# A change to a kernel

A Trainium2 kernel in Tile for eight cores. Each change is traced through the code before it is run; then its result is given, and at the end why.

## The inputs

From the reference program:

~~~python
kernel_name = 'mk_decoder_preln_d1_seqx_r4_e54141'
~~~

The reference program's inputs, by name, type and shape, before any split over the cores:

~~~text
x: bfloat16 [2, 512, 1024]
ctx_4096: bfloat16 [2, 1024, 1024]
L0_attn_Wq: bfloat16 [1024, 1024]
L0_attn_Wk: bfloat16 [1024, 256]
L0_attn_Wv: bfloat16 [1024, 256]
L0_attn_Wo: bfloat16 [1024, 1024]
L0_xattn_x1_scale: bfloat16 [1]
L0_xattn_x1_zp: bfloat16 [1]
L0_xattn_x2_scale: bfloat16 [1]
L0_xattn_x2_zp: bfloat16 [1]
L0_ffn_weight: bfloat16 [1024, 1024]
L0_ffn_bias: bfloat16 [1024]
~~~

## The kernel

This version passes the check below. Parts that the changes do not touch are left out, as marked.

~~~python
import ml_dtypes
import numpy as np
import concourse.bass as bass
import concourse.tile as tile
from concourse import mybir
from concourse.libnrt import (
    PhysicalAddress,
    get_dma_mask_from_physical,
    logical_to_physical_core_id,
)
F32 = mybir.dt.float32
BF16 = mybir.dt.bfloat16
FP16 = mybir.dt.float16
I32 = mybir.dt.int32
I16 = mybir.dt.int16
U8 = mybir.dt.uint8
ALU = mybir.AluOpType
ACTF = mybir.ActivationFunctionType
AX = mybir.AxisListType
ENG = mybir.EngineType
T = 512
D = 1024
NT = 4
KT = 8
HD = 32
P = 128
EPS = 1e-5
CHUNKS = (256, 256, 256, 256)
PIECES = ((0, 0, 512), (1, 0, 256), (1, 256, 256))
PIECES2 = ((0, 0, 256), (0, 256, 256), (1, 0, 256), (1, 256, 256))
SM_SCALE = 1.0 / float(np.sqrt(np.float32(HD)))
NORM2 = 72.0 * float(np.sqrt(HD))
def input_shard_spec():
    return {
        "x": ("core_a", None, None),
        "ctx_4096": ("core_a", ("core_b", "hbm"), None),
        "L0_attn_Wq": (None, ("core_b", "hbm")),
        "L0_attn_Wk": (None, ("core_b", "hbm")),
        "L0_attn_Wv": (None, ("core_b", "hbm")),
        "L0_ffn_weight": (("core_a", "core_b", "hbm"), None),
    }
def _rope_tables():
    inv = 1.0 / 500000.0 ** (np.arange(0, HD, 2, dtype=np.float32) / np.float32(HD))
    f = np.einsum("i,j->ij", np.arange(T, dtype=np.float32), inv.astype(np.float32))
    cos, sin = np.cos(f), np.sin(f)
    tab = np.concatenate([cos, cos, -sin, sin], axis=1).astype(np.float16)
    return np.ascontiguousarray(tab.reshape(NT, P, 2 * HD).transpose(1, 0, 2))
class _Peer:
    def __init__(self, arm):
        self.rank = arm.logical % 8
        self.base = arm.logical - self.rank
        self.node = arm.node_id_4
        self.phys = arm.pa.phys
    def to(self, r):
        ph = logical_to_physical_core_id(self.base + r, self.node, trn_type="TRN2")
        pa = PhysicalAddress.from_phys(ph)
        return pa.rid, pa.pnc, get_dma_mask_from_physical(self.phys, ph)
def _take(mask, taken, n):
    out = 0
    for e in range(16):
        if n and (mask & ~taken) >> e & 1:
            out |= 1 << e
            n -= 1
    assert n == 0
    return out
def kernel(tc: tile.TileContext, ins: dict, outs: list) -> None:
# ... lines 67 to 74 left out
    with (
        tc.tile_pool(name="per", bufs=1) as per,
        tc.tile_pool(name="wk", bufs=2) as wk,
    ):
        x_sb = per.tile([P, NT, D], BF16, name="x_sb")
        wqkv = per.tile([P, KT, 384], BF16, name="wqkv")
        wkv = per.tile([P, 2, KT, 64], BF16, name="wkv")
        wo = per.tile([P, KT, D], BF16, name="wo")
        craw = per.tile([P, 2, D], BF16, name="craw")
        cu8 = per.tile([P, 2, D], U8, name="cu8")
        cq = per.tile([P, 4, 2, D], FP16, name="cq")
        cqu = per.tile([P, 4, 2, D], U8, name="cqu")
        nrm = per.tile([P, NT, 10], F32, name="nrm")
        wf = per.tile([P, D], BF16, name="wf")
        wfi = per.tile([P, D], I16, name="wfi")
        wfh = per.tile([P, D], FP16, name="wfh")
        wfT = per.tile([P, KT, P], FP16, name="wfT")
        wfA = per.tile([P, 8, KT, P], FP16, name="wfA")
        bias_b = per.tile([P, D], BF16, name="bias_b")
        bias_q = per.tile([P, D], I16, name="bias_q")
        xres = per.tile([P, D], BF16, name="xres")
        rope = per.tile([P, NT, 2 * HD], FP16, name="rope")
        ident_b = per.tile([P, P], BF16, name="ident_b")
        ident_h = per.tile([P, P], FP16, name="ident_h")
        sc4 = per.tile([P, 4], BF16, name="sc4")
        sc = per.tile([P, 8], F32, name="sc")
        ones_b = per.tile([P, P], BF16, name="ones_b")
        ncs = per.tile([P, 384], F32, name="ncs")
        eps_t = per.tile([P, 1], F32, name="eps_t")
        mvo = per.tile([P, 2], F32, name="mvo")
        mvs = per.tile([P, NT, 2], F32, name="mvs")
        rss = per.tile([P, NT], F32, name="rss")
        cst = per.tile([P, 2], F32, name="cst")
        vaug = per.tile([P, NT, 2, HD + 1], BF16, name="vaug")
        qkT = per.tile([P, 4, NT, P], BF16, name="qkT")
        ctxS = per.tile([P, NT, 2, P], BF16, name="ctxS")
        ctxR = per.tile([P, 4, 2, P], BF16, name="ctxR")
        x1 = per.tile([P, D], F32, name="x1")
        x2 = per.tile([P, D], F32, name="x2")
        xh = per.tile([P, D], FP16, name="xh")
        xc = per.tile([P, D], F32, name="xc")
        qT = per.tile([P, KT, P], FP16, name="qT")
        gath = [per.tile([P, 8, n], BF16, name=f"gath{i}") for i, n in enumerate(CHUNKS)]
        dum = per.tile([P, T], BF16, name="dum")
        def ld_x(t):
            nc.sync.dma_start(out=x_sb[:, t, :], in_=x_d[t * P : (t + 1) * P, :])
# ... lines 121 to 131 left out
        nc.scalar.dma_start(out=rope[:], in_=rope_d[:, :, :])
        for i, nm in enumerate(("x1_scale", "x1_zp", "x2_scale", "x2_zp")):
            nc.gpsimd.dma_start(
                out=sc4[:, i : i + 1], in_=ins["L0_xattn_" + nm][:].partition_broadcast(P)
            )
        nc.scalar.preload_act_table_set("natural_log_exp_and_others")
        nc.vector.memset(eps_t[:], EPS)
        nc.vector.memset(cst[:, 0:1], float(np.log(256.0)))
        nc.vector.memset(cst[:, 1:2], -127.5 / 256.0)
        nc.vector.memset(dum[:], 0.0)
        nc.vector.memset(ones_b[:], 1.0)
        nc.vector.memset(vaug[:], 1.0)
        def prep_scalars():
            nc.vector.reciprocal(sc[:, 7:8], sc4[:, 0:1])
            nc.vector.reciprocal(sc[:, 2:3], sc4[:, 2:3])
            nc.gpsimd.tensor_scalar(sc[:, 1:2], sc4[:, 1:2], 1024.0, None, ALU.add)
            nc.gpsimd.tensor_copy(sc[:, 3:4], sc4[:, 3:4])
            nc.gpsimd.tensor_tensor(sc[:, 4:5], sc4[:, 0:1], sc4[:, 2:3], ALU.mult)
            nc.gpsimd.tensor_scalar(sc[:, 5:6], sc[:, 1:2], -1.0, None, ALU.mult)
            nc.gpsimd.tensor_scalar(sc[:, 6:7], sc4[:, 3:4], -1.0, None, ALU.mult)
            nc.scalar.activation(sc[:, 0:1], sc[:, 7:8], ACTF.Ln)
        def ln_stats(srcs):
            st = wk.tile([P, len(srcs), 6], F32, name="bnst", bufs=4)
            for i, s in enumerate(srcs):
                nc.vector.bn_stats(st[:, i, :], s)
            mv = wk.tile([P, 2], F32, name="mv", bufs=4)
            nc.vector.bn_aggr(mv[:], st[:])
            rs = wk.tile([P, 1], F32, name="rs", bufs=4)
            nc.scalar.activation(rs[:], mv[:, 1:2], ACTF.Ln, bias=eps_t[:])
            nc.scalar.activation(rs[:], rs[:], ACTF.Exp, scale=-0.5)
            return mv, rs
        with tc.collective(
            replica_groups=[list(range(8))],
            shared_outs=[mvs[:], wfA[:], ctxR[:], cqu[:]] + [g[:] for g in gath],
            sems=12,
        ) as cc:
            s_wf, s_ctx = cc.sems[0], cc.sems[1]
            s_cq = cc.sems[2]
            s_st = cc.sems[3]
            s_out = cc.sems[4:12]
            def tile_attention(ps):
                sq = wk.tile([P, NT, 10, HD], BF16, name="sq", bufs=1)
                full_t, cs_t, rp_t = {}, {}, {}
                mv0 = wk.tile([P, 2], F32, name="mv0", bufs=1)
                rs0 = wk.tile([P, 1], F32, name="rs0", bufs=1)
                mean_t = [mv0[:, 0:1]] + [mvs[:, t, 0:1] for t in range(1, NT)]
                rs_t = [rs0[:]] + [rss[:, t : t + 1] for t in range(1, NT)]
                tp_t, xT_t, mm_t, qk_t, pt_t, pv_t, cx_t = {}, {}, {}, {}, {}, {}, {}
                def warm(n):
                    wt = ps.tile([P, 384], F32, name="mm", bufs=1)
                    for _ in range(n):
                        nc.tensor.matmul(
                            wt[:], lhsT=dum[:, 0:P], rhs=dum[:, 0:384], start=True, stop=True
                        )
                def stats(x, mv):
                    st = wk.tile([P, 2, 6], F32, name="bnst", bufs=2)
                    for i in range(2):
                        nc.vector.bn_stats(st[:, i, :], x[:, 512 * i : 512 * i + 512])
                    nc.vector.bn_aggr(mv, st[:])
                def rstd_x(mv, rs):
                    nc.scalar.activation(rs, mv, ACTF.Ln, bias=eps_t[:])
                    nc.scalar.activation(rs, rs, ACTF.Exp, scale=-0.5)
                def peers(sem, src, dst):
                    for arm in tc.SwitchCoreId([ENG.Pool], n=256):
                        me = _Peer(arm)
# ... lines 197 to 210 left out
                def stat_send():
                    peers(s_st, mvo[:], lambda r: mvs[:, r, :])
                    for late in (craw, wo):
                        nc.gpsimd.memset(late[:, :, 0:1], 0.0)
                    for late in (wf, bias_b):
                        nc.gpsimd.memset(late[:, 0:1], 0.0)
                    nc.sync.dma_start(out=craw[:], in_=c_d.rearrange("(k p) n -> p k n", p=P))
                    nc.sync.dma_start(out=wf[:], in_=wf_d[:, :])
                    nc.sync.dma_start(out=wo[:], in_=wo_d[:, :].rearrange("(k p) n -> p k n", p=P))
                    nc.sync.dma_start(out=bias_b[:], in_=bias_d[:].partition_broadcast(P))
                    cc.wait_inc(s_st, 16, acquire=[mvs[:]])
                def trans(t):
                    xv = x_sb[:, t, :].rearrange("p (a k) -> p k a", k=KT)
                    xT_t[t] = wk.tile([P, KT, P], BF16, name="xT", bufs=3)
                    tp_t[t] = ps.tile([P, KT, P], BF16, name="tp", bufs=2)
                    for k in range(KT):
                        nc.tensor.transpose(tp_t[t][:, k, :], xv[:, k, :], ident_b[:])
                def trans_ev(t):
                    nc.scalar.copy(xT_t[t][:], tp_t[t][:])
                def colsum(c0, c1):
                    if c0 == 0:
                        cs_t[0] = ps.tile([P, 2, T], F32, name="s", bufs=2)
                    for k in range(KT):
                        w = wqkv[:, k, 0:256] if c0 == 0 else wkv[:, :, k, :]
                        nc.tensor.matmul(
                            cs_t[0][:, 0, c0:c1], lhsT=ones_b[:], rhs=w,
                            start=(k == 0), stop=(k == KT - 1),
                        )
                def colsum_ev():
                    nc.scalar.mul(ncs[:], cs_t[0][:, 0, 0:384], -1.0)
                def qkv_0():
                    mm_t[0] = ps.tile([P, 384], F32, name="mm", bufs=1)
                    for k in range(KT):
                        nc.tensor.matmul(
                            mm_t[0][:, 0:256], lhsT=xT_t[0][:, k, :], rhs=wqkv[:, k, 0:256],
                            start=(k == 0), stop=(k == KT - 1),
                        )
                def qkv_0b():
                    for k in range(KT):
                        nc.tensor.matmul(
                            mm_t[0][:, 256:384], lhsT=xT_t[0][:, k, :], rhs=wkv[:, :, k, :],
                            start=(k == 0), stop=(k == KT - 1),
                        )
                def qkv(t, k0=0, k1=KT):
                    if k0 == 0:
                        mm_t[t] = ps.tile([P, 384], F32, name="pv" if t % 2 else "mm", bufs=1)
                    for k in range(k0, k1):
                        nc.tensor.matmul(
                            mm_t[t][:], lhsT=xT_t[t][:, k, :], rhs=wqkv[:, k, :],
                            start=(k == 0), stop=(k == KT - 1),
                        )
                def evac(t):
                    qk_t[t] = wk.tile([P, 384], BF16, name="qk")
                    nc.vector.scalar_tensor_tensor(
                        qk_t[t][:], ncs[:], mean_t[t], mm_t[t][:], ALU.mult, ALU.add
                    )
                def scale_v(t):
                    nc.gpsimd.tensor_scalar(
                        vaug[:, t, :, 0:HD], qk_t[t][:, 320:384].rearrange("p (g d) -> p g d", g=2),
                        rs_t[t], None, ALU.mult,
                    )
                def scale_rope(t):
                    rp_t[t] = wk.tile([P, 2 * HD], BF16, name="rp", bufs=4)
                    nc.gpsimd.tensor_scalar(rp_t[t][:], rope[:, t, :], rs_t[t], None, ALU.mult)
                def norm_sq(t):
                    raw = qk_t[t][:]
                    nc.vector.tensor_tensor(sq[:, t, :, :], raw, raw, ALU.mult)
                def norm_sum(t):
                    nc.vector.tensor_reduce(nrm[:, t, :], sq[:, t, :, :], AX.X, ALU.add)
                def ropes(t):
                    qk = qk_t[t][:, 0:320].rearrange("p (a b c) -> p a b c", b=2, c=16)
                    cosb = rp_t[t][:, 0:HD].unsqueeze(1).to_broadcast([P, 10, HD])
                    r1 = wk.tile([P, 10, HD], BF16, name="r1")
                    r2 = wk.tile([P, 10, 2, 16], BF16, name="r2")
                    nc.vector.tensor_tensor(
                        r1[:], qk.rearrange("p a b c -> p a (b c)"), cosb, ALU.mult
                    )
                    for hf in range(2):
                        sb = rp_t[t][:, HD + 16 * hf : HD + 16 * hf + 16]
                        sb = sb.unsqueeze(1).to_broadcast([P, 10, 16])
                        nc.vector.tensor_tensor(r2[:, :, hf, :], qk[:, :, 1 - hf, :], sb, ALU.mult)
                    qr = wk.tile([P, 10, HD], BF16, name="qr", bufs=4)
                    nc.vector.tensor_tensor(
                        qr[:], r1[:], r2[:].rearrange("p a b c -> p a (b c)"), ALU.add
                    )
                    qk_t[t] = qr
                def qtrans(t):
                    tq = ps.tile([P, 4, P], BF16, name="tp", bufs=2)
                    for i in range(4):
                        if i < 2:
                            nc.tensor.transpose(
                                tq[:, i, :],
                                qk_t[t][:, 4 * i : 4 * i + 4, :].rearrange("p h d -> p (h d)"), ident_b[:],
                            )
                        else:
                            for c in range(0, P, HD):
                                nc.tensor.transpose(
                                    tq[c : c + HD, i, :], qk_t[t][:, 6 + i, :], ident_b[:],
                                    tile_position=(0, c),
                                )
                    nc.vector.tensor_copy(qkT[:, :, t, :], tq[:])
                def scores(t, j, last=False):
                    g, hh = divmod(j, 2)
                    w = (t + 1) * P
                    s = ps.tile([P, 2, T], F32, name="s", bufs=2)
                    for i in range(t + 1):
                        for h2 in range(2):
                            r = 32 * (2 * hh + h2)
                            nc.tensor.matmul(
                                s[:, h2, i * P : (i + 1) * P],
                                lhsT=qkT[r : r + 32, 2 + g, i, :],
                                rhs=qkT[r : r + 32, g, t, :],
                                start=True, stop=True, tile_position=(r, 0),
                            )
                    pt = wk.tile([P, 2, T], BF16, name="pt", bufs=14)
                    if last:
                        nc.scalar.activation(pt[:, :, w - P : w], s[:, :, w - P : w], ACTF.Exp, scale=SM_SCALE)
                        nc.scalar.activation(pt[:, :, 0 : w - P], s[:, :, 0 : w - P], ACTF.Exp, scale=SM_SCALE)
                    else:
                        nc.scalar.activation(pt[:, :, 0:w], s[:, :, 0:w], ACTF.Exp, scale=SM_SCALE)
                    pt_t[t, j] = pt
                def select(t, j):
                    dg = pt_t[t, j][:, :, t * P : (t + 1) * P]
                    nc.gpsimd.affine_select(
                        dg, dg, pattern=[[0, 2], [1, P]], compare_op=ALU.is_ge, fill=0.0,
                        base=0, channel_multiplier=-1,
                    )
                def values(t, j, d=0):
                    g, hh = divmod(j, 2)
                    def pv_tile(bank):
                        full = ps.tile([P, T], F32, name=bank, bufs=1)
                        full_t[t, g] = full_t[t, 1] = full
                        return full[:, 0 : 8 * (HD + 1)].rearrange("p (h c) -> p h c", h=8)
                    if j == 0:
                        bank = "pv" if t % 2 else "mm"
                        pv_t[t, 0] = pv_t[t, 1] = pv_tile(bank)
                    if (t, j) == (NT - 1, 2):
                        pv_t[t, 1] = ps.tile([P, 2, T], F32, name="s", bufs=2)[
                            :, 0, 0 : 8 * (HD + 1)
                        ].rearrange("p (h c) -> p h c", h=8)
                    for _ in range(d):
                        nc.tensor.matmul(
                            full_t[t, g][:, 8 * (HD + 1) :], lhsT=dum[:, 0:P],
                            rhs=dum[:, 8 * (HD + 1) :], start=True, stop=True,
                        )
                    for h2 in range(2):
                        for i in range(t + 1):
                            nc.tensor.matmul(
                                pv_t[t, g][:, 2 * j + h2, :],
                                lhsT=pt_t[t, j][:, h2, i * P : (i + 1) * P],
                                rhs=vaug[:, i, g, :],
                                start=(i == 0), stop=(i == t),
                            )
                def context(t, gs=(0, 2)):
                    g0, g1 = gs
                    pv = pv_t[t, g0][:, 4 * g0 : 4 * g1, :]
                    rl = wk.tile([P, 8], F32, name="rl", bufs=3)
                    rl = rl[:, 4 * g0 : 4 * g1]
                    nc.vector.reciprocal(rl.unsqueeze(2), pv[:, :, HD : HD + 1])
                    if t not in cx_t:
                        cx_t[t] = wk.tile([P, 2, P], BF16, name="cx")
                    nc.vector.tensor_tensor(
                        cx_t[t][:, g0:g1, :].rearrange("p g (h d) -> p (g h) d", d=HD),
                        pv[:, :, 0:HD], rl.unsqueeze(2).to_broadcast([P, 4 * (g1 - g0), HD]), ALU.mult,
                    )
                def context_t(t, gs=(0, 2)):
                    g0, g1 = gs
                    tcx = ps.tile([P, 2, P], BF16, name="tp", bufs=2)
                    for g in range(g0, g1):
                        nc.tensor.transpose(tcx[:, g, :], cx_t[t][:, g, :], ident_b[:])
                    nc.vector.tensor_copy(ctxS[:, t, g0:g1, :], tcx[:, g0:g1, :])
                def in_range():
                    g1 = wk.tile([P, NT * 10], BF16, name="g1")
                    nc.vector.tensor_scalar(
                        g1[:], nrm[:].rearrange("p t h -> p (t h)"), NORM2, None, ALU.is_le
                    )
                    return g1
                def count_ok(g1):
                    cnt = ps.tile([1, NT * 10], F32, name="tp", bufs=2)
                    nc.tensor.matmul(cnt[:], lhsT=ones_b[:, 0:1], rhs=g1[:], start=True, stop=True)
                    return cnt
                def count(cnt):
                    ok = wk.tile([1, 1], I32, name="ok")
                    with nc.allow_low_precision("counts up to 5120"):
                        nc.vector.tensor_reduce(ok[:], cnt[:], AX.X, ALU.add)
                    return ok
                def exact_attention():
                    mask = per.tile([P, NT, T], BF16, name="mask")
# ... lines 399 to 404 left out
                    with tc.For_i(0, 2 * NT) as m:
                        g, t = (m >> 2) & 1, m & 3
                        q = wk.tile([P, 1, P], BF16, name="qx")
                        k = wk.tile([P, 1, NT, P], BF16, name="kx")
                        v = wk.tile([P, NT, 1, HD + 1], BF16, name="vx")
# ... lines 410 to 412 left out
                        pv = ps.tile([P, 4, HD + 1], F32, name="pv", bufs=1)
                        for hh in range(2):
                            s = ps.tile([P, 2, T], F32, name="s", bufs=2)
# ... lines 416 to 422 left out
                            sm = wk.tile([P, 2, T], F32, name="sm", bufs=1)
                            mk = mask[:, bass.ds(t, 1), :]
                            nm = wk.tile([P, 2], F32, name="nmax")
# ... lines 426 to 431 left out
                            pe = wk.tile([P, 2, T], BF16, name="pe", bufs=1)
                            tp = ps.tile([P, 2, NT, P], BF16, name="tp", bufs=2)
# ... lines 434 to 441 left out
                            pT = wk.tile([P, 2, NT, P], BF16, name="pT", bufs=1)
# ... lines 443 to 450 left out
                        rl = wk.tile([P, 4], F32, name="rlx")
                        nc.vector.reciprocal(rl[:].unsqueeze(2), pv[:, :, HD : HD + 1])
                        cx = wk.tile([P, 4, HD], BF16, name="cxx")
# ... lines 454 to 456 left out
                        tcx = ps.tile([P, P], BF16, name="tp", bufs=2)
# ... lines 458 to 462 left out
                def ffn_bias():
                    nc.gpsimd.tensor_scalar(bias_q[:], bias_b[:], 256.0, 0.0, ALU.mult, ALU.add)
                def ffn_weight():
                    nc.vector.tensor_scalar(wfi[:], wf[:], 256.0, 0.0, ALU.mult, ALU.add)
                def ffn_weight_h():
                    nc.vector.tensor_copy(wfh[:], wfi[:])
                def ctx_quant(k):
                    nc.gpsimd.tensor_scalar(
                        cu8[:, k, :], craw[:, k, :], sc[:, 2:3], sc[:, 3:4], ALU.mult, ALU.add
                    )
                def ctx_send():
                    peers(
                        s_cq, cu8[:].rearrange("p k n -> p (k n)"),
                        lambda r: cqu[:, r, :, :].rearrange("p k n -> p (k n)"),
                    )
                    cc.wait_inc(s_cq, 16, acquire=[cqu[:]])
                def sc2(t, j, last=False):
                    scores(t, j)
                    scores(t, j + 1, last)
                def sel2(t, j):
                    select(t, j)
                    select(t, j + 1)
                def val2(t, j, d=0):
                    values(t, j, d)
                    values(t, j + 1, d)
                def norms(t):
                    norm_sq(t)
                    norm_sum(t)
# ... lines 491 to 508 left out
                evac(0)
                scale_v(0)
                trans(1)
                trans_ev(1)
                ropes(0)
                trans(2)
                rstd_x(mvs[:, :, 1], rss[:])
                trans_ev(2)
                prep_scalars()
                for t in range(1, NT):
                    scale_rope(t)
                qkv(1, 0, 2)
                qtrans(0)
                qkv(1, 2, 5)
                sc2(0, 0)
                qkv(1, 5, 8)
                evac(1)
                trans(3)
                trans_ev(3)
                ctx_quant(0)
                scale_v(1)
                ropes(1)
                qkv(2, 0, 3)
                sc2(0, 2)
                qkv(2, 3, 5)
                ffn_weight()
                qtrans(1)
                qkv(2, 5, 8)
                evac(2)
                sel2(0, 0)
                sel2(0, 2)
                scale_v(2)
                ctx_quant(1)
                sc2(1, 0)
                qkv(3, 0, 3)
                ropes(2)
                scores(1, 2)
                qkv(3, 3, 5)
                scores(1, 3)
                qtrans(2)
                qkv(3, 5, 8)
                evac(3)
                scale_v(3)
# ... lines 552 to 555 left out
                sel2(1, 2)
                val2(0, 0, 1)
                val2(0, 2, 1)
                qtrans(3)
                scores(2, 2)
                val2(1, 0, 1)
                scores(2, 3)
                sel2(2, 0)
                sel2(2, 2)
                context(0)
                val2(1, 2, 1)
                scores(3, 0)
                norms(0)
                norms(1)
                ffn_weight_h()
                context(1)
                val2(2, 0, 1)
                scores(3, 1)
                norms(2)
                norms(3)
                g1 = in_range()
                sel2(3, 0)
                context_t(0)
                val2(2, 2, 1)
                scores(3, 2)
                context(2)
                context_t(1)
                scores(3, 3, True)
                sel2(3, 2)
                cnt = count_ok(g1)
                values(3, 0)
                ok = count(cnt)
                values(3, 1)
                context_t(2)
                context(3, (0, 1))
                ok = nc.values_load(
                    ok[0:1, 0:1], engines=[ENG.PE, ENG.Activation, ENG.DVE, ENG.Pool, ENG.SP],
                    min_val=0, max_val=P * NT * 10,
                )
                values(3, 2)
                values(3, 3)
                context(3, (1, 2))
                context_t(3, (0, 1))
                context_t(3, (1, 2))
                with tc.If(ok < P * NT * 10):
                    exact_attention()
                ffn_bias()
            with (
                tc.tile_pool(name="psA", bufs=1, space=bass.MemoryType.PSUM) as ps,
                tc.manual_schedule(engines={ENG.PE, ENG.Activation, ENG.DVE, ENG.Pool}),
            ):
                tile_attention(ps)
            for arm in tc.SwitchCoreId([ENG.Pool], n=256):
                me = _Peer(arm)
                half = me.rank - me.rank % 4
                taken, trs = 0, []
                for j in range(4):
                    rid, pnc, mask = me.to(half + j)
                    m = _take(mask, taken, 4)
                    taken |= m
                    trs.append(
                        bass.RemoteDMATransfer(
                            dma_engine_mask=m,
                            srcs=[ctxS[:, j, :, :].rearrange("p g q -> p (g q)")],
                            dsts=[
                                bass.Dst(
                                    ctxR[:, me.rank % 4, :, :].rearrange("p g q -> p (g q)"),
                                    rid=rid, pnc=pnc, write_sem=s_ctx.sem,
                                )
                            ],
                        )
                    )
                cc.remote_dma_fused(trs)
            cc.wait_inc(s_ctx, 16, acquire=[ctxR[:]])
            def rstd(st, bias):
                mv = wk.tile([P, 2], F32, name="mv", bufs=4)
                nc.vector.bn_aggr(mv[:], st[:])
                rs = wk.tile([P, 1], F32, name="rs", bufs=4)
                nc.scalar.activation(rs[:], mv[:, 1:2], ACTF.Ln, bias=eps_t[:])
                nc.scalar.activation(rs[:], rs[:], ACTF.Exp, scale=-0.5, bias=bias)
                return mv[:, 0:1], rs
            with (
                tc.tile_pool(name="psB", bufs=1, space=bass.MemoryType.PSUM, reuse_waits="tile") as ps,
                tc.manual_schedule(engines={ENG.PE, ENG.Activation, ENG.DVE, ENG.Pool}),
            ):
                def warm(n):
                    wt = ps.tile([P, T], F32, name="wt", bufs=1)
                    for _ in range(n):
                        nc.tensor.matmul(wt[:], lhsT=dum[:, 0:P], rhs=dum[:], start=True, stop=True)
                def cols(k):
                    return slice(k[0] * P, k[1] * P)
                def transposes(src, k, tag):
                    tq = ps.tile([P, k[1] - k[0], P], FP16, name=tag, bufs=2 if tag == "tp" else 1)
                    for i in range(k[0], k[1]):
                        nc.tensor.transpose(tq[:, i - k[0], :], src[:, i * P : (i + 1) * P], ident_h[:])
                    return tq
                K0, K1, K2 = (0, 2), (2, 5), (5, 8)
                tw = ps.tile([P, KT, P], FP16, name="tp", bufs=2)
                for k in range(KT):
                    nc.tensor.transpose(tw[:, k, :], wfh[:, k * P : (k + 1) * P], ident_h[:])
                nc.scalar.copy(wfT[:], tw[:])
                inc = cc.remote_dma_broadcast_einops(
                    wfA[:].rearrange("p r k o -> p r (k o)"), wfT[:].rearrange("p k o -> p (k o)"),
                    remote_sem=s_wf, repeat="R p f -> S p R f",
                )
                cc.wait_inc(s_wf, inc, acquire=[wfA[:]])
                for i in range(KT):
                    dst, src = cq[:, i // 2, i % 2, :], cqu[:, i // 2, i % 2, :]
                    if i in (1, 4, 6):
                        nc.scalar.activation(dst, src, ACTF.Identity, bias=sc[:, 6:7])
                    else:
                        nc.vector.tensor_scalar(dst, src, sc[:, 6:7], None, ALU.add)
                a = [ps.tile([P, T], F32, name="acc", bufs=5) for _ in PIECES]
                st = wk.tile([P, len(PIECES), 6], F32, name="bnst2", bufs=2)
                for i, (n, c0, w) in enumerate(PIECES):
                    nc.tensor.matmul(
                        a[i][:, 0:w], lhsT=ident_b[:],
                        rhs=xres[:, n * T + c0 : n * T + c0 + w], start=True, stop=False,
                    )
                warm(1)
                for i, (n, c0, w) in enumerate(PIECES):
                    cs = slice(n * T + c0, n * T + c0 + w)
                    for k in range(KT):
                        nc.tensor.matmul(
                            a[i][:, 0:w], lhsT=ctxR[:, k // 2, k % 2, :], rhs=wo[:, k, cs],
                            start=False, stop=(k == KT - 1),
                        )
                    nc.vector.bn_stats(st[:, i, :], a[i][:, 0:w])
                    nc.scalar.copy(x1[:, cs], a[i][:, 0:w])
                warm(7)
                mean, rs = rstd(st, sc[:, 0:1])
                b = [ps.tile([P, T], F32, name="acc", bufs=5) for _ in PIECES2]
                def center(x):
                    nm = wk.tile([P, 1], F32, name="nm")
                    nc.vector.tensor_scalar(nm[:], mean, -1.0, None, ALU.mult)
                    nc.vector.tensor_scalar(xc[:, cols(K0)], x[:, cols(K0)], mean, None, ALU.subtract)
                    nc.gpsimd.tensor_scalar(
                        xc[:, cols(K1)], x[:, cols(K1)], 1.0, nm[:], ALU.mult, ALU.add
                    )
                    nc.vector.tensor_scalar(xc[:, cols(K2)], x[:, cols(K2)], mean, None, ALU.subtract)
                def clip2(eng, k):
                    eng.tensor_scalar(xh[:, cols(k)], xh[:, cols(k)], 1024.0, 1279.0, ALU.max, ALU.min)
                def mm2(i, k):
                    n, c0, w = PIECES2[i]
                    for kk in range(*k):
                        nc.tensor.matmul(
                            b[i][:, 0:w], lhsT=qT[:, kk, :],
                            rhs=cq[:, kk // 2, kk % 2, n * T + c0 : n * T + c0 + w],
                            start=(kk == 0), stop=(kk == K1[1] - 1),
                        )
                center(x1)
                nc.vector.tensor_scalar(
                    xh[:, cols(K0)], xc[:, cols(K0)], rs[:], sc[:, 1:2], ALU.mult, ALU.add
                )
                nc.gpsimd.tensor_scalar(
                    xh[:, cols(K1)], xc[:, cols(K1)], rs[:], sc[:, 1:2], ALU.mult, ALU.add
                )
                nc.scalar.activation(
                    xh[:, cols(K2)], xc[:, cols(K2)], ACTF.Identity, scale=rs[:], bias=sc[:, 1:2]
                )
                clip2(nc.vector, K0)
                clip2(nc.vector, K2)
                clip2(nc.vector, K1)
                t0 = transposes(xh, K0, "tp")
                nc.scalar.activation(qT[:, 0:2, :], t0[:], ACTF.Identity, bias=sc[:, 5:6])
                t2 = transposes(xh, K2, "wt")
                nc.vector.tensor_scalar(qT[:, 5:8, :], t2[:], sc[:, 5:6], None, ALU.add)
                t1 = transposes(xh, K1, "tp")
                nc.scalar.activation(qT[:, 2:5, :], t1[:], ACTF.Identity, bias=sc[:, 5:6])
                for k in (K0, K2, K1):
                    mm2(0, k)
                    mm2(1, k)
                st = wk.tile([P, len(PIECES2), 6], F32, name="bnst3", bufs=1)
                for i, (n, c0, w) in enumerate(PIECES2):
                    cs = slice(n * T + c0, n * T + c0 + w)
                    if i > 1:
                        for k in (K0, K2, K1):
                            mm2(i, k)
                    nc.vector.scalar_tensor_tensor(
                        x2[:, cs], b[i][:, 0:w], sc[:, 4:5], x1[:, cs], ALU.mult, ALU.add
                    )
                    nc.vector.bn_stats(st[:, i, :], x2[:, cs])
                warm(7)
                mean, rs = rstd(st, cst[:, 0:1])
                xi = per.tile([P, D], I16, name="xi")
                xT3 = per.tile([P, KT, P], FP16, name="xT3")
                parts = ((0, 0, 128), (0, 128, 256), (1, 0, 256), (2, 0, 256), (3, 0, 256))
                f = [ps.tile([P, T], F32, name="acc", bufs=5) for _ in parts]
                def ffn(i, k):
                    c, c0, c1 = parts[i]
                    o0 = sum(CHUNKS[:c]) + c0
                    for kk in range(*k):
                        nc.tensor.matmul(
                            f[i][:, 0 : c1 - c0], lhsT=xT3[:, kk, :],
                            rhs=wfA[:, o0 // P : (o0 + c1 - c0) // P, kk, :],
                            start=(kk == 0), stop=(kk == K1[1] - 1),
                        )
                def half3(k):
                    nc.vector.tensor_copy(xh[:, cols(k)], xi[:, cols(k)])
                center(x2)
                nc.vector.tensor_scalar(xi[:, cols(K0)], xc[:, cols(K0)], rs[:], None, ALU.mult)
                nc.gpsimd.tensor_scalar(
                    xi[:, cols(K1)], xc[:, cols(K1)], rs[:], 0.0, ALU.mult, ALU.add
                )
                nc.scalar.activation(xi[:, cols(K2)], xc[:, cols(K2)], ACTF.Copy, scale=rs[:])
                half3(K0)
                half3(K2)
                half3(K1)
                t0 = transposes(xh, K0, "tp")
                nc.scalar.copy(xT3[:, 0:2, :], t0[:])
                t2 = transposes(xh, K2, "wt")
                nc.vector.tensor_copy(xT3[:, 5:8, :], t2[:])
                t1 = transposes(xh, K1, "tp")
                nc.scalar.copy(xT3[:, 2:5, :], t1[:])
                for k in (K0, K2):
                    ffn(0, k)
                    ffn(1, k)
# ... lines 773 to 775 left out
                def post_a(i):
                    c, c0, c1 = parts[i]
                    w, o0 = c1 - c0, sum(CHUNKS[:c]) + c0
                    o1[i] = wk.tile([P, w], I16, name=f"o1{w}")
                    nc.scalar.activation(
                        o1[i][:], f[i][:, 0:w], ACTF.Identity,
                        bias=cst[:, 1:2], scale=1.0 / 256.0,
                    )
                    o2[i] = wk.tile([P, w], I16, name=f"o2{w}")
                    nc.vector.tensor_tensor(o2[i][:], o1[i][:], bias_q[:, o0 : o0 + w], ALU.add)
                def post_b(i):
                    c, c0, c1 = parts[i]
                    w, o0 = c1 - c0, sum(CHUNKS[:c]) + c0
                    nc.vector.scalar_tensor_tensor(
                        gath[c][:, 0, c0:c1], o2[i][:], 1.0 / 256.0, x2[:, o0 : o0 + w], ALU.mult, ALU.add
                    )
                post_a(0)
                post_a(1)
                post_b(0)
                post_b(1)
                for i in range(2, len(parts)):
                    for k in (K0, K2, K1):
                        ffn(i, k)
                    post_a(i)
                    post_b(i)
            for arm in tc.SwitchCoreId([ENG.Pool, ENG.SP], n=256):
                me = _Peer(arm)
                def store(c, r0, r1):
                    o0 = sum(CHUNKS[:c])
                    nc.sync.dma_start(
                        out=out_d[r0 * P : r1 * P, o0 : o0 + CHUNKS[c]].rearrange(
                            "(r p) n -> p r n", p=P
                        ),
                        in_=gath[c][:, r0:r1, :],
                    )
                if me.rank == 0:
                    store(0, 0, 1)
                    store(1, 0, 1)
                for c, w in enumerate(CHUNKS):
                    if me.rank:
                        rid, pnc, mask = me.to(0)
                        cc.remote_dma(
                            gath[c][:, me.rank, :], gath[c][:, 0, :],
                            remote_sem=s_out[2 * c + me.rank // 4],
                            pid=pnc, routing_id=rid, dma_engine_mask=_take(mask, 0, 8),
                        )
                    else:
                        for h in range(2):
                            r0 = 4 * h if h or c > 1 else 1
                            cc.wait_inc(
                                s_out[2 * c + h], 8 * (3 + h), acquire=[gath[c][:, max(r0, 1) : 4 * h + 4, :]]
                            )
                            store(c, r0, 4 * h + 4)
~~~

## The check

Each version is built for the chip and then run in the instruction-level simulator with its race detector on. The run must end, and the outputs must be finite and agree with the reference within bounds. A version can fail by a data race, a semaphore race, a deadlock, NaN or inf, wrong values, a read of memory that it has not written, or a refusal by the build. The simulator fills memory that was never written with NaN and refuses most reads of bytes that still belong to an earlier tile. Tile gives a tile its slot at its first write; tiles of one tag take their slots in the order in which the code first writes them, while other ready work may be reordered; a deadlock over slots is found when the kernel is built.

## Change 1, to the kernel above

~~~diff
--- before.py
+++ after.py
@@ -26,7 +26,7 @@
 P = 128
 EPS = 1e-5
 CHUNKS = (256, 256, 256, 256)
-PIECES = ((0, 0, 512), (1, 0, 256), (1, 256, 256))
+PIECES = ((0, 0, 512), (1, 0, 256), (1, 256, 128), (1, 384, 128))
 PIECES2 = ((0, 0, 256), (0, 256, 256), (1, 0, 256), (1, 256, 256))
 SM_SCALE = 1.0 / float(np.sqrt(np.float32(HD)))
 NORM2 = 72.0 * float(np.sqrt(HD))
@@ -136,20 +136,19 @@
             )
         nc.scalar.preload_act_table_set("natural_log_exp_and_others")
         nc.vector.memset(eps_t[:], EPS)
-        nc.vector.memset(cst[:, 0:1], float(np.log(256.0)))
+        nc.vector.memset(cst[:, 0:1], -0.5)
         nc.vector.memset(cst[:, 1:2], -127.5 / 256.0)
         nc.vector.memset(dum[:], 0.0)
         nc.vector.memset(ones_b[:], 1.0)
         nc.vector.memset(vaug[:], 1.0)
         def prep_scalars():
-            nc.vector.reciprocal(sc[:, 7:8], sc4[:, 0:1])
+            nc.vector.reciprocal(sc[:, 0:1], sc4[:, 0:1])
             nc.vector.reciprocal(sc[:, 2:3], sc4[:, 2:3])
             nc.gpsimd.tensor_scalar(sc[:, 1:2], sc4[:, 1:2], 1024.0, None, ALU.add)
             nc.gpsimd.tensor_copy(sc[:, 3:4], sc4[:, 3:4])
             nc.gpsimd.tensor_tensor(sc[:, 4:5], sc4[:, 0:1], sc4[:, 2:3], ALU.mult)
             nc.gpsimd.tensor_scalar(sc[:, 5:6], sc[:, 1:2], -1.0, None, ALU.mult)
             nc.gpsimd.tensor_scalar(sc[:, 6:7], sc4[:, 3:4], -1.0, None, ALU.mult)
-            nc.scalar.activation(sc[:, 0:1], sc[:, 7:8], ACTF.Ln)
         def ln_stats(srcs):
             st = wk.tile([P, len(srcs), 6], F32, name="bnst", bufs=4)
             for i, s in enumerate(srcs):
@@ -163,12 +162,12 @@
         with tc.collective(
             replica_groups=[list(range(8))],
             shared_outs=[mvs[:], wfA[:], ctxR[:], cqu[:]] + [g[:] for g in gath],
-            sems=12,
+            sems=10,
         ) as cc:
             s_wf, s_ctx = cc.sems[0], cc.sems[1]
             s_cq = cc.sems[2]
             s_st = cc.sems[3]
-            s_out = cc.sems[4:12]
+            s_out = cc.sems[4:10]
             def tile_attention(ps):
                 sq = wk.tile([P, NT, 10, HD], BF16, name="sq", bufs=1)
                 full_t, cs_t, rp_t = {}, {}, {}
@@ -225,8 +224,10 @@
                     tp_t[t] = ps.tile([P, KT, P], BF16, name="tp", bufs=2)
                     for k in range(KT):
                         nc.tensor.transpose(tp_t[t][:, k, :], xv[:, k, :], ident_b[:])
-                def trans_ev(t):
-                    nc.scalar.copy(xT_t[t][:], tp_t[t][:])
+                def trans_ev(t, parts=1):
+                    for k in range(0, KT, KT // parts):
+                        ks = slice(k, k + KT // parts)
+                        nc.scalar.copy(xT_t[t][:, ks, :], tp_t[t][:, ks, :])
                 def colsum(c0, c1):
                     if c0 == 0:
                         cs_t[0] = ps.tile([P, 2, T], F32, name="s", bufs=2)
@@ -373,12 +374,12 @@
                         cx_t[t][:, g0:g1, :].rearrange("p g (h d) -> p (g h) d", d=HD),
                         pv[:, :, 0:HD], rl.unsqueeze(2).to_broadcast([P, 4 * (g1 - g0), HD]), ALU.mult,
                     )
-                def context_t(t, gs=(0, 2)):
+                def context_t(t, gs=(0, 2), ev=nc.vector.tensor_copy):
                     g0, g1 = gs
                     tcx = ps.tile([P, 2, P], BF16, name="tp", bufs=2)
                     for g in range(g0, g1):
                         nc.tensor.transpose(tcx[:, g, :], cx_t[t][:, g, :], ident_b[:])
-                    nc.vector.tensor_copy(ctxS[:, t, g0:g1, :], tcx[:, g0:g1, :])
+                    ev(ctxS[:, t, g0:g1, :], tcx[:, g0:g1, :])
                 def in_range():
                     g1 = wk.tile([P, NT * 10], BF16, name="g1")
                     nc.vector.tensor_scalar(
@@ -509,7 +510,7 @@
                 evac(0)
                 scale_v(0)
                 trans(1)
-                trans_ev(1)
+                trans_ev(1, 2)
                 ropes(0)
                 trans(2)
                 rstd_x(mvs[:, :, 1], rss[:])
@@ -519,6 +520,7 @@
                     scale_rope(t)
                 qkv(1, 0, 2)
                 qtrans(0)
+                norms(0)
                 qkv(1, 2, 5)
                 sc2(0, 0)
                 qkv(1, 5, 8)
@@ -530,10 +532,11 @@
                 ropes(1)
                 qkv(2, 0, 3)
                 sc2(0, 2)
-                qkv(2, 3, 5)
+                qkv(2, 3, 6)
                 ffn_weight()
                 qtrans(1)
-                qkv(2, 5, 8)
+                qkv(2, 6, 8)
+                ffn_weight_h()
                 evac(2)
                 sel2(0, 0)
                 sel2(0, 2)
@@ -545,6 +548,7 @@
                 scores(1, 2)
                 qkv(3, 3, 5)
                 scores(1, 3)
+                norms(1)
                 qtrans(2)
                 qkv(3, 5, 8)
                 evac(3)
@@ -556,50 +560,53 @@
                 sel2(1, 2)
                 val2(0, 0, 1)
                 val2(0, 2, 1)
+                scores(2, 2)
                 qtrans(3)
-                scores(2, 2)
-                val2(1, 0, 1)
                 scores(2, 3)
                 sel2(2, 0)
                 sel2(2, 2)
                 context(0)
+                scores(3, 0)
+                val2(1, 0, 1)
                 val2(1, 2, 1)
-                scores(3, 0)
-                norms(0)
-                norms(1)
-                ffn_weight_h()
+                norms(2)
+                scores(3, 1)
                 context(1)
                 val2(2, 0, 1)
-                scores(3, 1)
-                norms(2)
                 norms(3)
                 g1 = in_range()
                 sel2(3, 0)
+                scores(3, 2)
+                scores(3, 3, True)
                 context_t(0)
                 val2(2, 2, 1)
-                scores(3, 2)
                 context(2)
                 context_t(1)
-                scores(3, 3, True)
                 sel2(3, 2)
                 cnt = count_ok(g1)
                 values(3, 0)
+                values(3, 1)
                 ok = count(cnt)
-                values(3, 1)
-                context_t(2)
                 context(3, (0, 1))
+                context_t(2, ev=nc.scalar.copy)
+                values(3, 2)
+                values(3, 3)
                 ok = nc.values_load(
                     ok[0:1, 0:1], engines=[ENG.PE, ENG.Activation, ENG.DVE, ENG.Pool, ENG.SP],
                     min_val=0, max_val=P * NT * 10,
                 )
-                values(3, 2)
-                values(3, 3)
                 context(3, (1, 2))
-                context_t(3, (0, 1))
+                context_t(3, (0, 1), nc.scalar.copy)
                 context_t(3, (1, 2))
                 with tc.If(ok < P * NT * 10):
                     exact_attention()
                 ffn_bias()
+                for i in range(KT):
+                    dst, src = cq[:, i // 2, i % 2, :], cqu[:, i // 2, i % 2, :]
+                    if i in (1, 4, 6):
+                        nc.scalar.activation(dst, src, ACTF.Identity, bias=sc[:, 6:7])
+                    else:
+                        nc.vector.tensor_scalar(dst, src, sc[:, 6:7], None, ALU.add)
             with (
                 tc.tile_pool(name="psA", bufs=1, space=bass.MemoryType.PSUM) as ps,
                 tc.manual_schedule(engines={ENG.PE, ENG.Activation, ENG.DVE, ENG.Pool}),
@@ -627,12 +634,13 @@
                     )
                 cc.remote_dma_fused(trs)
             cc.wait_inc(s_ctx, 16, acquire=[ctxR[:]])
-            def rstd(st, bias):
+            def rstd(st):
                 mv = wk.tile([P, 2], F32, name="mv", bufs=4)
                 nc.vector.bn_aggr(mv[:], st[:])
                 rs = wk.tile([P, 1], F32, name="rs", bufs=4)
-                nc.scalar.activation(rs[:], mv[:, 1:2], ACTF.Ln, bias=eps_t[:])
-                nc.scalar.activation(rs[:], rs[:], ACTF.Exp, scale=-0.5, bias=bias)
+                nc.gpsimd.scalar_tensor_tensor(
+                    rs[:], mv[:, 1:2], EPS, cst[:, 0:1], ALU.add, ALU.pow
+                )
                 return mv[:, 0:1], rs
             with (
                 tc.tile_pool(name="psB", bufs=1, space=bass.MemoryType.PSUM, reuse_waits="tile") as ps,
@@ -659,12 +667,6 @@
                     remote_sem=s_wf, repeat="R p f -> S p R f",
                 )
                 cc.wait_inc(s_wf, inc, acquire=[wfA[:]])
-                for i in range(KT):
-                    dst, src = cq[:, i // 2, i % 2, :], cqu[:, i // 2, i % 2, :]
-                    if i in (1, 4, 6):
-                        nc.scalar.activation(dst, src, ACTF.Identity, bias=sc[:, 6:7])
-                    else:
-                        nc.vector.tensor_scalar(dst, src, sc[:, 6:7], None, ALU.add)
                 a = [ps.tile([P, T], F32, name="acc", bufs=5) for _ in PIECES]
                 st = wk.tile([P, len(PIECES), 6], F32, name="bnst2", bufs=2)
                 for i, (n, c0, w) in enumerate(PIECES):
@@ -683,16 +685,20 @@
                     nc.vector.bn_stats(st[:, i, :], a[i][:, 0:w])
                     nc.scalar.copy(x1[:, cs], a[i][:, 0:w])
                 warm(7)
-                mean, rs = rstd(st, sc[:, 0:1])
+                mean, rs = rstd(st)
                 b = [ps.tile([P, T], F32, name="acc", bufs=5) for _ in PIECES2]
-                def center(x):
+                def center(x, gain):
                     nm = wk.tile([P, 1], F32, name="nm")
-                    nc.vector.tensor_scalar(nm[:], mean, -1.0, None, ALU.mult)
-                    nc.vector.tensor_scalar(xc[:, cols(K0)], x[:, cols(K0)], mean, None, ALU.subtract)
+                    nc.vector.tensor_scalar(nm[:], mean, gain, -1.0, ALU.mult, ALU.mult)
+                    nc.vector.tensor_scalar(
+                        xc[:, cols(K0)], x[:, cols(K0)], mean, gain, ALU.subtract, ALU.mult
+                    )
                     nc.gpsimd.tensor_scalar(
-                        xc[:, cols(K1)], x[:, cols(K1)], 1.0, nm[:], ALU.mult, ALU.add
-                    )
-                    nc.vector.tensor_scalar(xc[:, cols(K2)], x[:, cols(K2)], mean, None, ALU.subtract)
+                        xc[:, cols(K1)], x[:, cols(K1)], gain, nm[:], ALU.mult, ALU.add
+                    )
+                    nc.vector.tensor_scalar(
+                        xc[:, cols(K2)], x[:, cols(K2)], mean, gain, ALU.subtract, ALU.mult
+                    )
                 def clip2(eng, k):
                     eng.tensor_scalar(xh[:, cols(k)], xh[:, cols(k)], 1024.0, 1279.0, ALU.max, ALU.min)
                 def mm2(i, k):
@@ -703,7 +709,7 @@
                             rhs=cq[:, kk // 2, kk % 2, n * T + c0 : n * T + c0 + w],
                             start=(kk == 0), stop=(kk == K1[1] - 1),
                         )
-                center(x1)
+                center(x1, sc[:, 0:1])
                 nc.vector.tensor_scalar(
                     xh[:, cols(K0)], xc[:, cols(K0)], rs[:], sc[:, 1:2], ALU.mult, ALU.add
                 )
@@ -736,7 +742,7 @@
                     )
                     nc.vector.bn_stats(st[:, i, :], x2[:, cs])
                 warm(7)
-                mean, rs = rstd(st, cst[:, 0:1])
+                mean, rs = rstd(st)
                 xi = per.tile([P, D], I16, name="xi")
                 xT3 = per.tile([P, KT, P], FP16, name="xT3")
                 parts = ((0, 0, 128), (0, 128, 256), (1, 0, 256), (2, 0, 256), (3, 0, 256))
@@ -752,7 +758,7 @@
                         )
                 def half3(k):
                     nc.vector.tensor_copy(xh[:, cols(k)], xi[:, cols(k)])
-                center(x2)
+                center(x2, 256.0)
                 nc.vector.tensor_scalar(xi[:, cols(K0)], xc[:, cols(K0)], rs[:], None, ALU.mult)
                 nc.gpsimd.tensor_scalar(
                     xi[:, cols(K1)], xc[:, cols(K1)], rs[:], 0.0, ALU.mult, ALU.add
@@ -800,6 +806,8 @@
                     post_b(i)
             for arm in tc.SwitchCoreId([ENG.Pool, ENG.SP], n=256):
                 me = _Peer(arm)
+                def sem_of(c, r):
+                    return 2 * c + r // 4 if c < 2 else c + 2
                 def store(c, r0, r1):
                     o0 = sum(CHUNKS[:c])
                     nc.sync.dma_start(
@@ -816,13 +824,13 @@
                         rid, pnc, mask = me.to(0)
                         cc.remote_dma(
                             gath[c][:, me.rank, :], gath[c][:, 0, :],
-                            remote_sem=s_out[2 * c + me.rank // 4],
+                            remote_sem=s_out[sem_of(c, me.rank)],
                             pid=pnc, routing_id=rid, dma_engine_mask=_take(mask, 0, 8),
                         )
                     else:
-                        for h in range(2):
-                            r0 = 4 * h if h or c > 1 else 1
+                        for h in range(2) if c < 2 else (2,):
+                            r0, r1, n = ((1, 4, 3), (4, 8, 4), (0, 8, 7))[h]
                             cc.wait_inc(
-                                s_out[2 * c + h], 8 * (3 + h), acquire=[gath[c][:, max(r0, 1) : 4 * h + 4, :]]
+                                s_out[sem_of(c, r1 - 1)], 8 * n, acquire=[gath[c][:, max(r0, 1) : r1, :]]
                             )
-                            store(c, r0, 4 * h + 4)
+                            store(c, r0, r1)
~~~

### Trace

1. The hunks, in order.
 - `PIECES`: three to four pieces; touches `a`, `st`, tag `acc`.
 - `cst[:, 0:1]` becomes -0.5; `sc[:, 0:1]` becomes a reciprocal; the `Ln` into it goes.
 - `sems` 12 to 10, `s_out` six long.
 - `trans_ev` in parts; `context_t` takes `ev`.
 - Moves: `norms`, `ffn_weight_h`, `qkv(2,...)` split, `scores`, `qtrans(3)`, `val2`, `context_t`, `count`, `values_load`; tags `s`, `tp`, `mm`, `pv`, `pt`, `cx`.
 - The `cq` loop moves from psB to the end of `tile_attention`.
 - `rstd` on Pool with `ALU.pow`; `center` takes a gain.
 - Final gather: semaphore map, waits and stores.

2. `PIECES`. Columns are 0:512, 512:768, 768:896 and 896:1024, so `x1` is covered once. `st` has four records, 96 bytes. The old pieces were already unequal (512, 256, 256), so `bn_aggr` already combined groups of different counts. Banks: `acc` 5, `tp` 2, `wt` 1, total 8. Do the `acc` slots cycle without a deadlock? `a` takes 0,1,2,3. `b[0]` takes 4; `b[1]`, `b[2]`, `b[3]` take 0,1,2, released by the `bn_stats` and `scalar.copy` of `a[0..2]`, all emitted earlier. `f[0]` takes 3 after `a[3]`; `f[1]` takes 4 after `b[0]`'s `scalar_tensor_tensor`; `f[2..4]` take 0,1,2 after `b[1..3]`. Each release precedes its reuse.

3. Each `a[i]` opens with an identity matmul, `start=True`, then adds with `start=False`. Each tile has a bank, so no `start` clears another group's bits; the Trainium skill's PSUM page says such a clear covers the whole bank over the written quadrants. DVE and ACT both read one `a[i]`; Tile orders two engines on the same bank of a tensor.

4. Scalars. `sc[:, 0:1]` is written by `nc.vector.reciprocal(sc[:, 0:1], sc4[:, 0:1])` in `prep_scalars`, before `center(x1, sc[:, 0:1])`. Column 7 has no remaining printed reader. `cst[:, 0:1]` is read only by `rstd` in the printed lines; `exact_attention` is partly left out.

5. `rstd`: `(var + EPS) pow (-0.5)` with `in0`, `in1` and `out` all F32 `[P, 1]` in SBUF, so Pool touches no PSUM. Is `scalar_tensor_tensor` with `pow` legal on Pool? The Trainium skill does not say; this stays an uncertainty. `mv` comes from DVE and `rs` goes to DVE, ACT and Pool, all tile dependencies.

6. Algebra of `center`. Before, `rs` was exp(-0.5 ln(var+eps) + bias): rstd/scale, where `sc[:, 0:1]` was ln(1/scale), or 256·rstd. Now `rs` is rstd. K0 and K2 give `(x - mean) * gain`; K1 gives `x * gain + nm` with `nm = mean * gain * -1`. Both equal gain·(x - mean). The second call passes 256.0, matching the old log(256). Two pointer scalars (`mean`, `sc`) are both F32, as sharing one dtype register requires.

7. Gather semaphores. `sem_of`: c=0 gives 0,1; c=1 gives 2,3; c=2 gives 4; c=3 gives 5; six indices, six entries. Each sender adds 8, as in the old 8·3 and 8·4. c=0, h=0: (1,4,3), `sem_of(0,3)`=0, wait 24 from ranks 1–3. h=1: (4,8,4), index 1, wait 32 from ranks 4–7. c=3: (0,8,7), index 5, wait 56 from ranks 1–7. Can a partial set meet a wait? No: each threshold is the total of all increments on its semaphore. Row 0 for c=2,3 is local, written by `post_b`; for c=0,1 it goes out by `store(c, 0, 1)`. All rows are stored once.

8. `trans_ev(1, 2)` copies 0:4 and 4:8, complete before its consumer by tile dependency. `qkv(2)` runs 0–3, 3–6, 6–8, one start at k=0 and one stop at k=7.

9. `norms` moved. `norm_sq` takes `qk_t[t]`, which `ropes` replaces by `qr` of shape `[P, 10, HD]`. `norms(0)` follows `ropes(0)`, `norms(1)` follows `ropes(1)`, `norms(2)` follows `ropes(2)`. `ropes(3)` is not printed; it sits in lines left out and must precede the printed `qtrans(3)`, which slices `qk_t[t]` in three dimensions. `norms(3)` comes later. `qr` has four slots. `in_range` follows `norms(3)`, so all of `nrm` is written.

10. `ffn_weight_h` follows `ffn_weight`, which writes `wfi`.

11. `s` and `pt`. `scores(2, 2)` before `qtrans(3)` reads `qkT` blocks 0–2 only, filled by `qtrans(0..2)`. `scores(3, 0)` follows `qtrans(3)`. Assuming the unseen lines hold `scores(2, 0)` and `(2, 1)`, `pt` tiles 15 and 16 are (3,2) and (3,3), reusing the slots of (0,0) and (0,1), whose readers `val2(0, 0, 1)` come earlier on PE. `values(3, 2)` takes a new `s` tile in the slot of `scores(3, 2)`, whose Exp is already ahead on ACT.

12. `mm` and `pv`. `val2(0)` uses `mm`, read by `context(0)`, which precedes `val2(2, 0, 1)`. `val2(1)` uses `pv`, read by `context(1)`, which precedes `values(3, 0)`. `select(2)` and `select(3)` precede their `values`.

13. `cx` has two slots: 0 and 2 share, 1 and 3 share. `context_t(0)` precedes `context(2)`; `context_t(1)` precedes `context(3, (0, 1))`. With that context now before `context_t(2)`, does slot 0 lose data? No: t=3 holds slot 1, and its second half writes the same tile.

14. `tp` order: `context_t(0)` A, `context_t(1)` B, `cnt` A, `context_t(2)` B, `context_t(3, (0, 1))` A, last B. `cnt` needs the copy of `context_t(0)`, earlier on DVE. The next A needs `count(cnt)`, emitted before it. ACT's copies wait on PE transposes emitted just before, and their output is bf16 SBUF from a PSUM read, which is legal. `context_t(3, (0, 1), nc.scalar.copy)` binds `ev` as third argument.

15. Cross-engine cycle around `count` and `values_load`? DVE's `count` needs PE's `cnt` matmul; `context(3, (0, 1))` needs `values(3, 0)` and `(3, 1)`, now both ahead on PE; PE's `values(3, 2)` needs Pool's `sel2(3, 2)`, ahead on Pool. No edge points back.

16. `cq` loop. It reads `cqu`, acquired in `ctx_send`; that call is in lines left out, inside `tile_attention` since the function is local to it, and before the loop if in either gap. `sc[:, 6:7]` was written in `prep_scalars`. The loop touches no PSUM, and `cq` is read only by `mm2`. The Pool sending of `ctxS` does not wait on it.

17. Forecast: no printed line yields a race, cycle or wrong value. The riskiest new access is rank 0's full-chunk read `gath[c][:, 0:8]`, closed by the wait of 56, the sum of seven increments of 8, with row 0 local. The remaining doubt is builder acceptance of `pow` on Pool. The version is expected to pass.

Verdict before the run: it passes the check (chance of passing: 84 in 100).

### Result

The version was refused by the build.

~~~text
ValueError: I-1689: Engine Pool is invalid for TensorScalarPtr instruction. Must be DVE. A scalar_tensor_tensor runs only on the Vector engine (DVE), and the compiler refuses the program. Use nc.vector.scalar_tensor_tensor
~~~

## Why change 1 failed

Another version passed the same check. Against the failing version:

~~~diff
--- before.py
+++ after.py
@@ -638,9 +638,8 @@
                 mv = wk.tile([P, 2], F32, name="mv", bufs=4)
                 nc.vector.bn_aggr(mv[:], st[:])
                 rs = wk.tile([P, 1], F32, name="rs", bufs=4)
-                nc.gpsimd.scalar_tensor_tensor(
-                    rs[:], mv[:, 1:2], EPS, cst[:, 0:1], ALU.add, ALU.pow
-                )
+                nc.gpsimd.tensor_scalar(rs[:], mv[:, 1:2], EPS, None, ALU.add)
+                nc.gpsimd.tensor_tensor(rs[:], rs[:], cst[:, 0:1], ALU.pow)
                 return mv[:, 0:1], rs
             with (
                 tc.tile_pool(name="psB", bufs=1, space=bass.MemoryType.PSUM, reuse_waits="tile") as ps,
~~~

The message reports an engine rule: a `scalar_tensor_tensor` runs only on the Vector engine, and the build refuses one issued to Pool. The rule comes from the message.

The changed `rstd` issues `nc.gpsimd.scalar_tensor_tensor(rs[:], mv[:, 1:2], EPS, cst[:, 0:1], ALU.add, ALU.pow)`. It is the only Pool call of that name in the printed code. `evac`, the `x2` update and `post_b` use `nc.vector`. The message calls the instruction TensorScalarPtr and says it must be on DVE. Operand shapes, dtypes and values play no part.

The repair keeps the work on Pool in two permitted forms. `nc.gpsimd.tensor_scalar(rs[:], mv[:, 1:2], EPS, None, ALU.add)` forms var + EPS. `nc.gpsimd.tensor_tensor(rs[:], rs[:], cst[:, 0:1], ALU.pow)` then raises it to -0.5. The formula is unchanged and the refused instruction is gone, so this cures the fault. `ALU.pow` stays on Pool, so the power operation was not the objection. The new read of `rs` follows a write of the same `[P, 1]` operand, and Tile tracks that dependency.

On a chip. The build refuses this version, so no program exists and nothing reaches a chip.

The trace in hindsight. Step 5 reached the right line and asked "Is `scalar_tensor_tensor` with `pow` legal on Pool?", then left it at "The Trainium skill does not say; this stays an uncertainty". Step 17 narrowed this to "builder acceptance of `pow` on Pool", which is the wrong half: the passing version keeps `ALU.pow` on Pool and drops only the instruction form. The forecast of a pass then treated an unanswered legality question as a minor doubt.

The printed code offered a sign. Every other `scalar_tensor_tensor` is on `nc.vector`, while the visible elementwise Pool work uses `tensor_scalar`, `tensor_tensor`, `tensor_copy`, `memset` and `affine_select`. That pattern does not prove the rule, but it marks this call as a new pairing of instruction and engine.

Step 7 speaks of a wait of 56. `cc.wait_inc` only declares that count; the later `store` waits through `acquire=`. Its totals of 24, 32 and 56 stand on recount. No second fault was named.

To carry over. When a change moves arithmetic to another engine, check the instruction form on that engine separately from its ALU operation. A `scalar_tensor_tensor` belongs on `nc.vector`; on Pool, the version that passed uses a `tensor_scalar` followed by a `tensor_tensor`.
